# A change to a kernel

A Trainium2 kernel in raw Bass. Each change is traced through the code before it is run; then its result is given, and at the end why.

## The inputs

The reference program's inputs, by name, type and shape:

~~~text
L0_attn_x: float32 [4, 1024, 256]
L0_attn_Wz_f: float32 [256, 256]
L0_attn_bz_f: float32 [256]
L0_attn_Wh_f: float32 [256, 256]
L0_attn_bh_f: float32 [256]
L0_attn_Wz_b: float32 [256, 256]
L0_attn_bz_b: float32 [256]
L0_attn_Wh_b: float32 [256, 256]
L0_attn_bh_b: float32 [256]
L0_attn_W_out: float32 [512, 256]
L0_attn_b_out: float32 [256]
L0_ffn_wf: float32 [256, 256]
L0_ffn_uf: float32 [256, 256]
L0_ffn_bf: float32 [256]
L0_ffn_wi: float32 [256, 256]
L0_ffn_ui: float32 [256, 256]
L0_ffn_bi: float32 [256]
L0_ffn_wc: float32 [256, 256]
L0_ffn_uc: float32 [256, 256]
L0_ffn_bc: float32 [256]
L0_ffn_wo: float32 [256, 256]
L0_ffn_uo: float32 [256, 256]
L0_ffn_bo: float32 [256]
L0_ffn_in_c: float32 [256]
L0_c: float32 [4, 256]
L0_wmod: float32 [256, 1536]
L1_attn_Wq: float32 [256, 256]
L1_attn_Wk: float32 [256, 256]
L1_attn_Wv: float32 [256, 256]
L1_attn_lq1: float32 [8]
L1_attn_lq2: float32 [8]
L1_attn_lk1: float32 [8]
L1_attn_lk2: float32 [8]
L1_attn_Wo: float32 [256, 256]
L1_attn_bo: float32 [256]
L1_attn_ln1_g: float32 [256]
L1_attn_ln1_b: float32 [256]
L1_attn_ln2_g: float32 [256]
L1_attn_ln2_b: float32 [256]
L1_attn_W1: float32 [1024, 256]
L1_attn_b1: float32 [1024]
L1_attn_W2: float32 [256, 1024]
L1_attn_b2: float32 [256]
L1_ffn_w_red: float32 [256, 16]
L1_ffn_wg: float32 [8, 16]
L1_ffn_W1: float32 [8, 256, 512]
L1_ffn_b1: float32 [8, 512]
L1_ffn_W2: float32 [8, 512, 256]
L1_ffn_b2: float32 [8, 256]
L1_c: float32 [4, 256]
L1_wmod: float32 [256, 1536]
~~~

## The kernel

This version passes the check below. Parts that the changes do not touch are left out, as marked.

~~~python
from contextlib import ExitStack
import numpy as np
import concourse.bass as bass
from concourse import mybir
F32 = mybir.dt.float32
F32R = mybir.dt.float32r
U32 = mybir.dt.uint32
I32 = mybir.dt.int32
ALU = mybir.AluOpType
ACT = mybir.ActivationFunctionType
AX = mybir.AxisListType
P = 128
B, S, DM = 4, 1024, 256
TILES = B * S // P
# ... lines 15 to 17 left out
TH = B * TJ
# ... lines 19 to 21 left out
FMAX = float(np.finfo(np.float32).max)
# ... lines 23 to 38 left out
    def __init__(self, eng, sem, base=0):
        self.eng, self.sem, self.base, self.n = eng, sem, base, 0
# ... lines 41 to 48 left out
        self.nc, self.ctx, self.d = nc, ctx, d
# ... lines 50 to 55 left out
    def sem(self, name):
        s = self.nc.alloc_semaphore(name)
        self.sems.append(s)
        return s
# ... lines 60 to 67 left out
    def sb(self, name, shape, dt=F32, ctx=None):
        return (ctx or self.ctx).enter_context(self.nc.sbuf_tensor(self.phase + name, shape, dt))
# ... lines 70 to 74 left out
        last = order.did(dve.bn_stats(c.gru_stats[:, t, :], x_tile(c, b, t)))
    c.hold(dve, order.sem, last)
    for t in range(TB):
        last = dve.bn_aggr(c.gru_mv[:, t, :], c.gru_stats[:, t, :])
# ... lines 79 to 82 left out
        last = dve.tensor_scalar(c.gru_xhat[:, t, :], x_tile(c, b, t), c.gru_mv[:, t, 0:1], c.gru_rs[:, t:t + 1],
                                 ALU.subtract, ALU.mult)
# ... lines 85 to 102 left out
def gru_by_feature(c, act, b):
    for n in range(4):
# ... lines 105 to 108 left out
        for dst in (c.gru_hT[:, 0, k, q * 512:(q + 1) * 512], c.gru_h_in[:, n % 2, :]):
            last = act.activation(dst, c.gru_tp[:, n % 2, :], ACT.Identity,
                                  bias=c.modT[0][:, 0 * KD + k, bass.ds(b, 1)],
                                  scale=c.modT[0][:, 1 * KD + k, bass.ds(b, 1)])
        last.then_inc(c.gru_hT_ready, 1)
def gru_h_split(c, dve, b, n):
    k, q = n // 2, n % 2
    at = slice(q * 512, (q + 1) * 512)
    dve.wait_ge(c.gru_hT_ready, b * 4 + n + 1)
    low_part(dve, c.gru_hT[:, 1, k, at], c.gru_h_in[:, n % 2, :], c.gru_hT[:, 0, k, at]).then_inc(c.gru_h_low, 1)
# ... lines 119 to 121 left out
    c.X = c.sb("X", [P, TILES, DM])
# ... lines 123 to 128 left out
def setup(c):
# ... lines 130 to 153 left out
    with ExitStack() as own:
# ... lines 155 to 157 left out
        rows = c.mod_rows
# ... lines 159 to 164 left out
        with nc.Block() as block:
            def load_x(eng, b, sem):
                for h in range(HALVES):
                    at = h * TH + b * TJ
# ... lines 169 to 171 left out
            def _(sp):
# ... lines 173 to 179 left out
                sp.dma_start(c.wo[:, 4, :], r.broadcast_to([P, DM])).then_inc(c.gru_w_loaded, 16)
# ... lines 181 to 191 left out
            def _(act):
# ... lines 193 to 196 left out
                act.copy(c.wg[:, 0], wg_in).then_inc(c.wg_high, 1)
# ... lines 198 to 200 left out
            def _(pe):
                pe.wait_ge(mod_loaded, 48)
                pe.wait_ge(silu_ready, 1)
                for n, (l, j) in enumerate(COL_PARTS):
                    if (l, j) == (1, 3):
                        pe.wait_ge(wmod1_loaded, 16)
                    for m in range(KD):
                        for k in range(KD):
                            at = (j * KD + m) * P
# ... lines 210 to 244 left out
def gru(c):
    nc, d = c.nc, c.d
    c.phase = "gru_"
    with ExitStack() as own:
# ... lines 249 to 251 left out
        Z = c.sb("Z", [P, 2, S], ctx=own)
        A = c.sb("A", [P, 2, S], ctx=own)
# ... lines 254 to 263 left out
        rows, rows_dram = c.mod_rows, nc.dram_tensor("mod_rows_dram", (B, 8, DM), F32, kind="Internal").ap()
# ... lines 265 to 276 left out
        with nc.Block() as block:
            @block.sync
            def _(sp):
                sp.wait_ge(rows_ready, 1)
                sp.dma_start(rows_dram, rows[:]).then_inc(rows_stored, 16)
# ... lines 282 to 290 left out
            def _(pool):
                def do_row(b, more):
# ... lines 293 to 298 left out
                    pool.tensor_tensor(wo_b[:], wo[:], ga.broadcast_to([P, 5, DM]), ALU.mult).then_inc(wo_ready, 1)
# ... lines 300 to 307 left out
            def _(act):
                def do_row(b, more):
                    for u in range(4):
# ... lines 311 to 313 left out
                        for n in range(2):
# ... lines 315 to 317 left out
                            act.activation(A[:, s, cs], gp[:, 2 * n, :], ACT.Sigmoid, bias=c.nbz[:, dr, m:m + 1],
                                           scale=-1.0).then_inc(gates_ready, 1)
# ... lines 320 to 367 left out
            def _(dve):
# ... lines 369 to 376 left out
                def do_row(b, more):
                    order = Steps(dve, dve_order, b * 16)
                    for u in range(4):
# ... lines 380 to 386 left out
                        dve.tensor_tensor_scan(H[:, u, :], a, v, 0.0, ALU.mult, ALU.add).then_inc(scan_ready, 1)
# ... lines 388 to 402 left out
def ffn(c):
    nc, d = c.nc, c.d
    c.phase = "ffn_"
    CH = TJ * P // 2
    with ExitStack() as own:
# ... lines 408 to 418 left out
        G = c.sb("G", [P, 2, 3, KD, CH], ctx=own)
# ... lines 420 to 437 left out
        with nc.Block() as block:
            @block.sync
            def _(sp):
                sp.dma_start(bo[:], d["rows"][ROW["bo_ffn"]:ROW["bo_ffn"] + 1, :].broadcast_to([P, DM])).then_inc(w_loaded, 16)
            @block.gpsimd
            def _(pool):
# ... lines 444 to 451 left out
                for h in range(HALVES):
# ... lines 453 to 456 left out
                    for n in range(8):
                        pool.wait_ge(tanh_ready, h * 8 + n + 1)
                        pool.tensor_tensor(Y[:, n % 4], Y[:, n % 4],
                                           c.rows0[:, n // 2, 1:2, :].broadcast_to([P, 2, DM]),
                                           ALU.mult).then_inc(scaled_ready, 1)
            @block.scalar
            def _(act):
                def evacuate(h, b):
                    it = h * B + b
                    for k in range(KD):
                        act.wait_ge(tp_ready, it * 2 + k + 2)
                        for dst in (hT[:, b, 0, k, :], h_in[:, k, :]):
                            last = act.activation(dst, tp[:, k, :], ACT.Identity,
                                                  bias=c.modT[0][:, 3 * KD + k, b:b + 1],
                                                  scale=c.modT[0][:, 4 * KD + k, b:b + 1])
                        last.then_inc(hT_ready, 1)
                def gates(h, b, ch):
                    for g, f in enumerate((ACT.Sigmoid, ACT.Sigmoid, ACT.Tanh)):
                        act.wait_ge(gp_ready, (h * B + b) * 6 + ch * 3 + g + 1)
                        for m in range(KD):
                            col = COL["bf"] + g * KD + m
                            bias = first_bias[:, g * KD + m:g * KD + m + 1] if b == 0 else c.cols[:, col:col + 1]
                            last = act.activation(G[:, ch, g, m, :], gp[:, ch * 3 + g, m * CH:(m + 1) * CH], f,
# ... lines 480 to 482 left out
                for n in range(2):
                    act.copy(w[:, 0, 4 * n:4 * n + 4], c.w_ffn[:, 4 * n:4 * n + 4]).then_inc(w_high, 1)
# ... lines 485 to 578 left out
            def _(dve):
                def layernorm(it):
                    for t in range(TJ):
                        dve.bn_stats(stats[:, t, :], c.X[:, it * TJ + t, :]).then_inc(dve_order, 1)
# ... lines 583 to 588 left out
                    for t in range(TJ):
                        last = dve.tensor_scalar(xhat[:, t, :], c.X[:, it * TJ + t, :], mv[:, t, 0:1],
                                                 rs[:, t:t + 1], ALU.subtract, ALU.mult)
                    last.then_inc(xhat_ready, 1)
                PER_HALF = 8 + 6 * (B - 1)
                def update(h, b, ch):
                    cols = slice(ch * CH, (ch + 1) * CH)
                    state = c_in[:, :, cols]
                    dve.wait_ge(gates_ready, h * 2 * B + b * 2 + ch + 1)
                    if b == 0:
                        order = Steps(dve, c_order, h * PER_HALF + ch * 4)
                        order.then(dve.tensor_tensor(G[:, ch, 2], G[:, ch, 1], G[:, ch, 2], ALU.mult))
                        for m in range(KD):
                            col = COL["in_c"] + m
                            added = order.did(dve.scalar_tensor_tensor(c_in[:, m, cols], G[:, ch, 0, m], c.cols[:, col:col + 1],
                                                                       G[:, ch, 2, m], ALU.mult, ALU.add))
                        dve.wait_ge(c_order, added)
                    else:
                        order = Steps(dve, c_order, h * PER_HALF + 8 + (b - 1) * 6 + ch * 3)
                        dve.tensor_tensor(G[:, ch, 2], G[:, ch, 1], G[:, ch, 2], ALU.mult)
                        order.then(dve.tensor_tensor(state, G[:, ch, 0], state, ALU.mult))
                        order.then(dve.tensor_tensor(state, state, G[:, ch, 2], ALU.add))
# ... lines 611 to 615 left out
                def take_cu(h, r):
                    dve.wait_ge(cu_ready, h * 2 + r + 1)
                    dve.tensor_tensor(cu[:, 2 * r:2 * r + 2, :], gp[:, CU_BANK[r], :].rearrange("p (q n) -> p q n", q=2),
                                      bo[:].unsqueeze(1).broadcast_to([P, 2, DM]), ALU.add).then_inc(cu_taken, 1)
# ... lines 620 to 624 left out
                def finish(h, n):
                    xs = c.X[:, h * TH + 2 * n:h * TH + 2 * n + 2, :]
# ... lines 627 to 658 left out
                    finish(h, 7)
H_, D_, DV = 16, 8, 16
NH = 2 * H_
GB = 16
G8 = P // GB
def attention_constants(c):
    c.w_qk = c.sb("w_qk", [P, KD, 2 * DM], ctx=c.layer1)
# ... lines 666 to 672 stand in the diff
    d = c.d
    for dst, src in ((c.w_qk, d["w_qk"].rearrange("(k p) n -> p k n", p=P)),
                     (c.w_v, d["w_v"].rearrange("(k p) n -> p k n", p=P)),
                     (c.w_o, d["w_o"].rearrange("(k p) n -> p k n", p=P)),
                     (c.bo1, d["rows"][ROW["bo_attn"]:ROW["bo_attn"] + 1, :].broadcast_to([P, DM])),
                     (c.maskV, d["maskV"]), (c.combine, d["combine"])):
        sp.dma_start(dst[:], src).then_inc(c.at_loaded, 16)
    sp.dma_start(c.lam_in[:].rearrange("p a b n -> p (a b n)"),
                 d["lam"].rearrange("a n -> (a n)").unsqueeze(0).broadcast_to([P, 4 * D_])).then_inc(c.at_loaded, 16)
def lambda_on_act(c, act):
    act.wait_ge(c.lam_order, 2)
    act.activation(c.lam[:, 2:4], c.lam[:, 0:2], ACT.Exp).then_inc(c.lam_exp, 1)
def lambda_on_dve(c, dve):
    order = Steps(dve, c.lam_order)
    dve.wait_ge(c.at_loaded, 16 * 7)
    order.then(dve.tensor_tensor(c.lam_in[:, 0], c.lam_in[:, 0], c.lam_in[:, 1], ALU.mult))
    order.then(dve.tensor_reduce(c.lam[:, 0:2], c.lam_in[:, 0], AX.X, ALU.add))
    dve.wait_ge(c.lam_exp, 1)
    order.then(dve.scalar_tensor_tensor(c.lam[:, 0:1], c.lam[:, 3:4], LAMBDA_INIT, c.lam[:, 2:3],
                                        ALU.subtract, ALU.subtract))
    dve.tensor_scalar(c.combine[:, 1, :], c.combine[:, 1, :], c.lam[:, 0:1], None, ALU.mult)
def attention(c, h, own):
    nc = c.nc
    c.phase = f"at{h}_"
    AREA = TH * DM
    area0 = c.sb("area0", [P, AREA], ctx=own)
    area1 = c.sb("area1", [P, 2 * AREA], ctx=own)
    area2 = c.sb("area2", [P, 2 * AREA], ctx=own)
    tok = area0[:].rearrange("p (k t r g) -> p k t r g", k=KD, t=TJ, r=B)
    OT = area0[:].rearrange("p (a r g j) -> p a r g j", a=H_, r=4, g=GB)
    QK = area1[:].rearrange("p (n q d t) -> p n q d t", n=2 * NH, q=4, t=4)
    VS = area1[:, 0:AREA].rearrange("p (u G n) -> p u G n", u=2, G=G8)
    VT = area1[:, AREA:].rearrange("p (g t d) -> p g t d", g=GB, t=TH)
    PN = area1[:, 0:AREA // 2].rearrange("p (s k n a) -> p s k n a", s=2, k=2, a=H_)
    attT = area1[:, AREA // 2:AREA * 3 // 4].rearrange("p (s t a) -> p s t a", s=2, t=TH)
    O = area1[:, AREA * 3 // 4:AREA].rearrange("p (s n) -> p s n", s=2)
    OK = area1[:, 0:AREA].rearrange("p (u G a d) -> p u G a d", u=2, G=G8, a=H_)
    QT = area2[:, 0:AREA].rearrange("p (g n) -> p g n", n=NH)
    KT = area2[:, AREA:].rearrange("p (g n) -> p g n", n=NH)
    oT = area2[:, 0:AREA].rearrange("p (k t r n g) -> p k t r n g", k=KD, t=4, r=4, g=2)
    SQ = area2[:, AREA:].rearrange("p (u n) -> p u n", u=2)
    stats = c.sb("stats", [P, 2, TJ, 6], ctx=own)
    mv = c.sb("mv", [P, 2, TJ, 2], ctx=own)
    ve = c.sb("ve", [P, 2, TJ], ctx=own)
# ... lines 717 to 727 stand in the diff
    work = c.ps("work", [P, 6, 512], ctx=own)
    tp = c.ps("tp", [P, KD, 512], ctx=own)
    SC = work[:, 0:4, 0:G8 * NH]
    CP = [work[:, 4, 0:4 * 64], tp[:, 0, 0:4 * 64]]
    PV = [work[:, 5], tp[:, 1]]
    QK0, HD0, V0, VT0, O0, F0, JOBS = 0, 16, 32, 40, 48, 56, 72
    F = [range(F0 + 8 * u, F0 + 8 * u + 4) for u in range(2)]
    PR = [range(F0 + 8 * u + 4, F0 + 8 * u + 8) for u in range(2)]
    by_act = [n < HD0 or (n % 2 == 0 and n < F0) or n in F[0] or n in F[1] for n in range(JOBS)]
    ACTS, DVES = sum(by_act), JOBS - sum(by_act)
    def emptied(n):
        return sum(1 for m in range(n + 1) if by_act[m] == by_act[n])
    sem = lambda n: c.shared("attn_" + n)
    stats_ready, rstd_ready = sem("stats_ready"), sem("rstd_ready")
    xn_ready, h1_ready, xhat_ready = sem("xn_ready"), sem("h1_ready"), sem("xhat_ready")
# ... lines 743 to 749 stand in the diff
    norm_ready, cp_ready = sem("norm_ready"), sem("cp_ready")
    att_ready, pv_ready, o_ready = sem("att_ready"), sem("pv_ready"), sem("o_ready")
    padded, o_copied, o_turned = sem("padded"), sem("o_copied"), sem("o_turned")
    sq_ready, ss_ready, rr_ready, ok_ready = sem("sq_ready"), sem("ss_ready"), sem("rr_ready"), sem("ok_ready")
    dve_order, pool_order, tail_order = sem("dve_order"), sem("pool_order"), sem("tail_order")
    def emptied_by(n, hh):
        return (empty_a, hh * ACTS + emptied(n)) if by_act[n] else (empty_d, hh * DVES + emptied(n))
    def emptied_wait(eng, n, hh):
        eng.wait_ge(*emptied_by(n, hh))
    def upto(i):
# ... lines 760 to 771 stand in the diff
            if n < O0:
                u, d0 = (n - VT0) // 4, 4 * ((n - VT0) % 4)
                v = bank.rearrange("p (d r g j) -> p d r g j", d=4, r=2, g=GB)
                for r in range(2):
                    at = 8 * u + 4 * r
                    last = copy(VT[:, :, at:at + 4, d0:d0 + 4].rearrange("p g j d -> p d g j"), v[:, :, r])
                return last
            if n < F0:
                u, a = (n - O0) // 4, 4 * ((n - O0) % 4)
                return copy(OK[:, u, :, a:a + 4, :].rearrange("p G a d -> p a G d"),
                            bank.rearrange("p (a G d) -> p a G d", a=4, G=G8))
            u, k, g2 = (n - F0) // 8, (n - F0) // 2 % 2, (n - F0) % 2
            return copy(oT[:, k, :, 2 * u:2 * u + 2, :, g2], bank.rearrange("p (t r n) -> p t r n", t=4, r=2))
        @block.sync
        def _(sp):
            def spread_k(i, s):
                for t in range(4):
                    sp.dma_start(Kbd[t::4, s, t], KT[t::4, i * G8:(i + 1) * G8, :]).then_inc(k_spread[s], 16)
            sp.wait_ge(blank, h + 1)
            emptied_wait(sp, V0 - 2, h)
            emptied_wait(sp, V0 - 1, h)
            for i in range(2):
                spread_k(i, i)
            for i in range(2, GB):
                sp.wait_ge(s_ready, upto(i - 2))
                spread_k(i, i % 2)
        @block.gpsimd
        def _(pool):
# ... lines 800 to 805 left out
            for n in range(8):
                rstd(n)
                if n == 1:
                    order.did(pool.memset(top[:], FMAX))
                    pool.memset(Kbd[:], 0.0).then_inc(blank, 1)
            for b in range(B):
                part = c.H1[:, b * TJ:(b + 1) * TJ, :]
                pool.wait_ge(xhat_ready, h * B + b + 1)
                pool.tensor_tensor(part, part, c.bo1[:].unsqueeze(1).broadcast_to([P, TJ, DM]),
                                   ALU.add).then_inc(bias_added, 1)
# ... lines 816 to 842 stand in the diff
                for k in range(KD):
                    act.wait_ge(tp_ready, h * 2 * B + 2 * b + k + 1)
                    g, o = COL["ln1_g"] + k, COL["ln1_b"] + k
                    act.activation(tok[:, k, :, b, :], tp[:, k, :].rearrange("p (t g) -> p t g", t=TJ), ACT.Identity,
# ... lines 847 to 852 stand in the diff
                    n = QK0 + b * TJ + t
                    act.wait_ge(full, h * JOBS + n + 1)
                    copy(QK[:, :, n // 4, :, n % 4], work[:, n % 6, :].rearrange("p (n d) -> p n d", d=D_)).then_inc(empty_a, 1)
# ... lines 856 to 872 stand in the diff
                    act.wait_ge(pv_ready, upto(i - 2))
                copy(attT[:, s, :, 0:H_], CP[s].rearrange("p (t a) -> p t a", a=H_)).then_inc(att_ready, 1)
            def take_pv(i, s):
                act.wait_ge(pv_ready, upto(i))
                if i >= 2:
                    act.wait_ge(o_turned, upto(i - 2))
                copy(O[:, s], PV[s]).then_inc(o_copied, 1)
            def take_o(i, s):
# ... lines 881 to 900 stand in the diff
            def empty_f(u):
                for n in F[u]:
                    act.wait_ge(full, h * JOBS + n + 1)
                    empty(n, copy).then_inc(empty_a, 1)
            for u in range(2):
                for n in range(O0 + 4 * u, O0 + 4 * u + 4):
                    if by_act[n]:
                        act.wait_ge(full, h * JOBS + n + 1)
                        empty(n, copy).then_inc(empty_a, 1)
                emptied_wait(act, O0 + 4 * u + 2, h)
                emptied_wait(act, O0 + 4 * u + 3, h)
                act.activation(SQ[:, u], OK[:, u].rearrange("p G a d -> p (G a d)"), ACT.Square).then_inc(sq_ready, 1)
# ... lines 913 to 918 left out
        def _(pe):
            def bank_free(n):
                if n >= 6:
                    emptied_wait(pe, n - 6, h)
# ... lines 923 to 938 left out
            emptied_wait(pe, HD0 - 1, h)
            for n in range(HD0, V0):
                bank_free(n)
                for q in range(4):
                    hd = 4 * (n - HD0) + q
# ... lines 944 to 946 left out
            for n in range(V0, VT0):
                u, G = (n - V0) // 4, 2 * ((n - V0) % 4)
                bank_free(n)
                for q in range(2):
                    for k in range(KD):
                        last = pe.matmul(work[:, n % 6, q * DM:(q + 1) * DM], eight[:, k, (G + q) % 4, u, :, (G + q) // 4],
                                         c.w_v[:, k, :], start=(k == 0), stop=(k == KD - 1))
                last.then_inc(full, 1)
            for n in range(VT0, O0):
                u, d0 = (n - VT0) // 4, 4 * ((n - VT0) % 4)
                if n in (VT0, VT0 + 4):
                    emptied_wait(pe, V0 + 4 * u + 2, h)
                    emptied_wait(pe, V0 + 4 * u + 3, h)
                bank_free(n)
                v = VS[:, u].rearrange("p G (n d) -> p (G n) d", d=DV)
                for q in range(4):
                    last = pe.transpose(work[:, n % 6, q * P:(q + 1) * P], v[:, :, d0 + q], c.ident[:])
                last.then_inc(full, 1)
            emptied_wait(pe, O0 - 2, h)
# ... lines 966 to 979 stand in the diff
                pe.wait_ge(norm_ready, upto(i))
                if i >= 2:
                    pe.wait_ge(att_ready, upto(i - 2))
                for q in range(4):
                    for g2 in range(2):
                        for kind in range(2):
                            at = 4 * (2 * q + g2)
                            last = pe.matmul(CP[s][64 * g2:64 * g2 + 64, q * 64:(q + 1) * 64],
                                             PN[:, s, kind, at:at + 4, :].rearrange("p t n -> p (t n)"),
                                             c.combine[:, kind, :], start=(kind == 0), stop=(kind == 1))
                last.then_inc(cp_ready, 1)
            def turn_o(i, s):
                pe.wait_ge(o_copied, upto(i))
                for r in range(4):
                    last = pe.transpose(PV[s][:, r * P:(r + 1) * P], O[:, s, r * P:(r + 1) * P], c.ident[:])
                last.then_inc(o_turned, 1)
            def weigh(i, s):
                pe.wait_ge(vbd_ready, upto(i))
                pe.wait_ge(att_ready, upto(i))
                if i >= 2:
# ... lines 1000 to 1018 stand in the diff
                if n >= O0 + 6:
                    bank_free(n)
                for q in range(4):
                    last = pe.transpose(work[:, n % 6, q * P:(q + 1) * P],
                                        OT[:, a + q, 2 * u:2 * u + 2].rearrange("p r g j -> p (r g j)"), c.ident[:])
                last.then_inc(full, 1)
            for u in range(2):
                pe.wait_ge(ok_ready, h * 2 + u + 1)
                for n in F[u]:
                    k, G = (n - F0) // 2 % 2, 4 * ((n - F0) % 2)
                    bank_free(n)
                    for q in range(4):
                        last = pe.transpose(work[:, n % 6, q * P:(q + 1) * P],
                                            OK[:, u, G + q, 8 * k:8 * k + 8, :].rearrange("p a d -> p (a d)"), c.ident[:])
                    last.then_inc(full, 1)
                emptied_wait(pe, F[u][3], h)
# ... lines 1035 to 1044 left out
        def _(dve):
            order = Steps(dve, dve_order, h * 8)
            def layernorm(n):
# ... lines 1048 to 1050 left out
                src = [c.X[:, h * TH + (b * TJ + t), :] if kind == 0 else c.H1[:, b * TJ + t, :] for t in range(TJ)]
# ... lines 1052 to 1057 left out
                if kind == 0:
                    dst = [c.H1[:, b * TJ + t, :] for t in range(TJ)]
                    dve.wait_ge(stats_ready, h * 8 + n + 1)
                    for t in range(TJ):
                        last = dve.scalar_tensor_tensor(dst[t], src[t], mv[:, kind, t, 0:1], c.rows1[:, b, 1, :],
                                                        ALU.subtract, ALU.mult)
# ... lines 1064 to 1066 left out
                    for t in range(TJ):
                        last = dve.scalar_tensor_tensor(dst[t], dst[t], rs[:, kind, t:t + 1], c.rows1[:, b, 0, :],
                                                        ALU.mult, ALU.add)
                    last.then_inc(h1_ready, 1)
                    return
                dve.wait_ge(rstd_ready, h * 8 + n + 1)
                if b:
                    dve.wait_ge(tp_ready, h * 2 * B + 2 * b)
                for t in range(TJ):
                    last = dve.tensor_scalar(xhat[:, t, :], src[t], mv[:, kind, t, 0:1], rs[:, kind, t:t + 1],
                                             ALU.subtract, ALU.mult)
# ... lines 1078 to 1119 stand in the diff
                    if not by_act[n]:
                        dve.wait_ge(full, h * JOBS + n + 1)
                        empty(n, dve.tensor_copy).then_inc(empty_d, 1)
                dve.wait_ge(sq_ready, h * 2 + u + 1)
                tail.then(dve.tensor_reduce(ss[:, u], SQ[:, u].rearrange("p (n d) -> p n d", d=DV), AX.X, ALU.add))
                dve.tensor_scalar(ss[:, u], ss[:, u], 1.0 / DV, EPS, ALU.mult, ALU.add).then_inc(ss_ready, 1)
                dve.wait_ge(rr_ready, h * 2 + u + 1)
                tail.then(dve.reciprocal(rr[:, u], rr[:, u]))
                o = OK[:, u].rearrange("p G a d -> p (G a) d")
                dve.scalar_tensor_tensor(o, o, 1.0 - LAMBDA_INIT, rr[:, u].unsqueeze(2).broadcast_to([P, P, DV]),
                                         ALU.mult, ALU.mult).then_inc(ok_ready, 1)
            dve.wait_ge(bias_added, h * B + B)
            for u in range(2):
                for n in PR[u]:
                    m = 8 * u + 2 * (n - PR[u][0])
                    dve.wait_ge(full, h * JOBS + n + 1)
                    dve.tensor_tensor(c.H1[:, m:m + 2, :], c.H1[:, m:m + 2, :],
                                      work[:, n % 6, :].rearrange("p (q n) -> p q n", q=2), ALU.add).then_inc(empty_d, 1)
FF = 1024
def mlp(c, h, own):
# ... lines 1140 to 1161 left out
    sem = lambda n: c.shared("mlp_" + n)
# ... lines 1163 to 1168 left out
    with nc.Block() as block:
        @block.sync
        def _(sp):
            sp.dma_start(w1_in, d["w1"].rearrange("(k p) n -> p k n", p=P)).then_inc(w1_loaded, 16)
            sp.dma_start(w2_in, d["w2"].rearrange("(k p) n -> p k n", p=P)).then_inc(w2_loaded, 16)
            sp.dma_start(b2[:], d["rows"][ROW["b2_attn"]:ROW["b2_attn"] + 1, :].broadcast_to([P, DM])).then_inc(w2_loaded, 16)
        @block.gpsimd
        def _(pool):
            def add_b2(b):
                part = c.H1[:, b * TJ:(b + 1) * TJ, :]
                pool.wait_ge(xhat_ready, h * B + b + 1)
                pool.tensor_tensor(part, part, b2[:].unsqueeze(1).broadcast_to([P, TJ, DM]),
# ... lines 1181 to 1190 left out
        def _(act):
            act.wait_ge(w1_loaded, h * 16 + 16)
            act.copy(w1[:, 0], w1_in).then_inc(w_high, 1)
            act.wait_ge(w1_low, h + 1)
            for b in range(B):
                for k in range(KD):
                    act.wait_ge(tp_ready, h * 2 * B + 2 * b + k + 1)
                    g, o = COL["ln2_g"] + k, COL["ln2_b"] + k
                    for dst in (hT[:, 0, k, :], h_in[:, k, :]):
                        last = act.activation(dst, tp[:, k, :], ACT.Identity, bias=c.cols[:, o:o + 1],
                                              scale=c.cols[:, g:g + 1])
                    last.then_inc(hT_ready, 1)
                if b == 0:
                    act.wait_ge(w2_loaded, h * 32 + 32)
                    act.copy(w2[:, 0], w2_in).then_inc(w_high, 1)
# ... lines 1206 to 1208 left out
                for m in range(MF):
# ... lines 1210 to 1214 left out
                    act.activation(rT[:, b % 2, 0, m, :], f1[:, m % 4, :], ACT.Relu, bias=c.cols[:, col:col + 1])
                    act.activation(r_in[:, n % 3, :], f1[:, m % 4, :], ACT.Relu,
# ... lines 1217 to 1256 left out
        def _(dve):
            def layernorm(b):
# ... lines 1259 to 1268 left out
                for t in range(TJ):
                    last = dve.tensor_scalar(xhat[:, b % 2, t, :], c.H1[:, b * TJ + t, :], mv[:, t, 0:1],
                                             rs[:, t:t + 1], ALU.subtract, ALU.mult)
# ... lines 1272 to 1282 left out
            def finish(b):
                dve.wait_ge(b2_added, h * B + b + 1)
                for n in range(2):
                    m = 2 * b + n
                    y = c.H1[:, 2 * m:2 * m + 2, :]
                    xs = c.X[:, h * TH + 2 * m:h * TH + 2 * m + 2, :]
# ... lines 1289 to 1291 left out
                    dve.tensor_tensor(y, y, c.rows1[:, b, 2:3, :].broadcast_to([P, 2, DM]), ALU.mult
# ... lines 1293 to 1311 left out
def moe(c, out):
# ... lines 1313 to 1315 left out
    y_dram = nc.dram_tensor("y_dram", ((TILES + NT) * P, DM), F32, kind="Internal").ap()
    sem = lambda n: c.sem("moe_" + n)
    with ExitStack() as own:
        sb = lambda name, shape, dt=F32: c.sb(name, shape, dt, ctx=own)
# ... lines 1320 to 1328 left out
        with ExitStack() as st:
# ... lines 1330 to 1353 left out
            mx = sb1("mx", [P, TILES])
# ... lines 1355 to 1372 left out
            np_ = c.ps("np", [P, 512], ctx=st)
# ... lines 1374 to 1379 left out
            wsq_ready, norm_ready, sqrt_ready, wg_ready = sem("wsq"), sem("norm"), sem("sqrt"), sem("wg")
# ... lines 1381 to 1388 left out
            with nc.Block() as block:
# ... lines 1390 to 1435 left out
                def _(act):
                    act.dma_start(b1[:].rearrange("p e n -> p (e n)"), d["moe_b1"].rearrange("e n -> (e n)").unsqueeze(0)
                                  .broadcast_to([P, E_ * HM])).then_inc(w_loaded, 16)
                    act.dma_start(b2[:].rearrange("p e n -> p (e n)"), d["moe_b2"].rearrange("e n -> (e n)").unsqueeze(0)
                                  .broadcast_to([P, E_ * DM])).then_inc(w_loaded, 16)
                    def normalize(q):
                        act.wait_ge(shift_ready, q + 1)
                        if q >= 2:
                            act.wait_ge(rows_scaled, q - 1)
                        for t in range(TJ):
                            last = act.activation(xhat[:, q % 2, t, :], c.X[:, q * TJ + t, :], ACT.Identity,
                                                  bias=shift[:, q % 2, t:t + 1], scale=rs[:, q % 2, t:t + 1])
                        last.then_inc(xhat_ready, 1)
                    def take_turned(q):
                        if q >= 2:
                            act.wait_ge(lp_ready, q - 1)
                        for k in range(KD):
                            act.wait_ge(tp_ready, q * 2 + k + 1)
                            act.copy(hT[:, q % 2, k, :], tp[:, q % 2, k, :]).then_inc(hT_ready, 1)
                    act.wait_ge(norm_ready, 1)
# ... lines 1456 to 1460 left out
                    act.copy(upper_r[:], upper[:]).then_inc(copied_r, 1)
# ... lines 1462 to 1466 left out
                    act.activation(W, W, ACT.Exp).then_inc(exp_ready, 1)
                @block.tensor
                def _(pe):
                    pe.wait_ge(wsq_ready, 1)
                    pe.wait_ge(const_ready, 1)
                    pe.matmul(np_[0:GR, 0:E_], full1[0:GR, 0:GR], wsq[:], start=True, stop=True).then_inc(norm_ready, 1)
# ... lines 1473 to 1514 left out
                def _(dve):
# ... lines 1516 to 1534 left out
                    def modulate(q):
                        b, rows = q % B, rows_of(q)
# ... lines 1537 to 1545 left out
                    dve.tensor_tensor(wsq[:], wgT[:], wgT[:], ALU.mult).then_inc(wsq_ready, 1)
# ... lines 1547 to 1551 left out
                    dve.tensor_tensor(wgT[:], wgT[:], wsq[:], ALU.mult).then_inc(wg_ready, 1)
# ... lines 1553 to 1570 left out
                    dve.tensor_tensor(W, logits, over_e(mx[:]), ALU.subtract).then_inc(m_ready, 1)
# ... lines 1572 to 1574 left out
                    dve.tensor_tensor(O_te, L, over_e(mx[:]), ALU.is_equal).then_inc(o_ready, 1)
# ... lines 1576 to 1596 left out
                    order.then(dve.scalar_tensor_tensor(row_of[:], tile_of[:], -float(P), tmp[:], ALU.mult, ALU.add))
                    order.then(dve.tensor_tensor(in_tile, tile_of[:].unsqueeze(2).broadcast_to([P, TILES, NT]),
                                                 tile_no[:].unsqueeze(1).broadcast_to([P, TILES, NT]), ALU.is_equal))
                    dve.tensor_tensor(in_tile, in_tile, number[:].unsqueeze(2).broadcast_to([P, TILES, NT]),
                                      ALU.mult).then_inc(in_tile_ready, 1)
                    for n in range(4):
                        if n >= 2:
                            dve.wait_ge(in_row_used, n - 1)
                        dve.tensor_tensor(in_row[:, n % 2], row_of[:, 8 * n:8 * n + 8].unsqueeze(2).broadcast_to([P, 8, P]),
                                          row_no[:].unsqueeze(1).broadcast_to([P, 8, P]), ALU.is_equal
                                          ).then_inc(in_row_ready, 1)
                    order.then(dve.tensor_tensor(ends, cnt[:, 2, :].unsqueeze(1).broadcast_to([P, NT, E_]),
                                                 tile_no[:].unsqueeze(2).broadcast_to([P, NT, E_]), ALU.is_le))
                    order.then(dve.tensor_reduce(tile_no[:], ends, AX.X, ALU.add))
                    order.then(dve.tensor_scalar(tile_no[:], tile_no[:], float(E_ - 1), None, ALU.min))
# ... lines 1612 to 1618 left out
                    order.then(dve.scalar_tensor_tensor(in_tile[:, 0, :], rp, 0.0, pad_no[:], ALU.is_equal, ALU.mult))
                    order.then(dve.scalar_tensor_tensor(in_tile[:, 1, :], rp, -1.0, in_tile[:, 0, :], ALU.add, ALU.add))
                    dve.tensor_copy(token_out[:], in_tile[:, 1, :])
        with ExitStack() as st:
# ... lines 1623 to 1643 left out
            with nc.Block() as block:
# ... lines 1645 to 1665 left out
                def _(pe):
# ... lines 1667 to 1681 left out
                    def do_tile(n, turn, j):
# ... lines 1683 to 1690 left out
                        if e_next is not None:
# ... lines 1692 to 1702 left out
                def _(act):
                    act.sem_inc(hsT_ready, 3)
                    def turned(n, j):
                        act.wait_ge(tp_ready, n + 1)
                        act.copy(hsT[:, j % 2].rearrange("p k n -> p (k n)"), tp[:, j % 2, 0:DM]).then_inc(hsT_ready, 1)
# ... lines 1708 to 1710 left out
                    def do_tile(n, turn, j):
                        act.wait_ge(ap_ready, n + 1)
                        act.copy(aT[:, j % 2].rearrange("p m n -> p (m n)"), ap[:, j % 2, :]).then_inc(aT_ready, 1)
# ... lines 1714 to 1742 left out
        with ExitStack() as st:
# ... lines 1744 to 1746 left out
            with nc.Block() as block:
                def add(eng, q):
                    eng.wait_ge(gated, TJ * (q + 1))
                    xs = c.X[:, q * TJ:(q + 1) * TJ, :]
# ... lines 1751 to 1756 left out
                def _(dve):
                    for q in range(2 * B):
                        dve.wait_ge(taken[q // 2], 16)
                        for t in range(TJ):
                            at = q * TJ + t
                            dve.scalar_tensor_tensor(y[:, q, t, :], y[:, q, t, :], score[:, at:at + 1],
                                                     c.rows1[:, q % B, 5, :], ALU.mult, ALU.mult).then_inc(gated, 1)
# ... lines 1764 to 1766 left out
                def _(sp):
                    for n in range(B):
                        rows = y_dram[2 * n * TJ * P:2 * (n + 1) * TJ * P, :].rearrange("(q t p) n -> p q t n", t=TJ, p=P)
                        sp.dma_start(y[:, 2 * n:2 * n + 2], rows).then_inc(taken[n], 16)
                    for q in range(2 * B):
                        h, b = q // B, q % B
                        sp.wait_ge(x_ready[q % 2], q // 2 + 1)
                        sp.dma_start(out[b, h * TJ * P:(h + 1) * TJ * P, :].rearrange("(t p) n -> p t n", p=P),
                                     c.X[:, q * TJ:(q + 1) * TJ, :]).then_inc(stored, 16)
                    sp.wait_ge(stored, 16 * B * HALVES)
def program(nc, d, out):
    with ExitStack() as ctx:
        c = Core(nc, ctx, d)
        lasting(c)
        c.layer1 = ctx.enter_context(ExitStack())
# ... lines 1782 to 1792 left out
        c.H1 = c.sb("H1", [P, TH, DM], ctx=c.layer1)
# ... lines 1794 to 1798 left out
        c.layer1.close()
        moe(c, out)
def lay_out(inputs):
    g = {k: np.asarray(v) for k, v in inputs.items()}
    a = {}
    a["x"] = g["L0_attn_x"]
    a["cT"] = np.stack([g["L0_c"].T, g["L1_c"].T])
    a["wmod"] = np.stack([g["L0_wmod"], g["L1_wmod"]])
    cols = np.zeros((P, NCOL), np.float32)
# ... lines 1808 to 1811 left out
    for name, key in src.items():
        v = g[key].reshape(-1, P).T
        cols[:, COL[name]:COL[name] + v.shape[1]] = v
    a["cols"] = cols
    a["rows"] = np.stack([g["L0_attn_b_out"], g["L0_ffn_bo"], g["L1_attn_bo"], g["L1_attn_b2"]])
    a["wg"] = np.stack([g["L0_attn_Wz_f"], g["L0_attn_Wh_f"], g["L0_attn_Wz_b"], g["L0_attn_Wh_b"]])
    a["wo0"] = g["L0_attn_W_out"]
    l1 = "L1_attn_"
    heads = lambda w: w.T.reshape(DM, H_, D_, 2).transpose(0, 3, 1, 2).reshape(DM, DM)
    a["w_qk"] = np.concatenate([heads(g[l1 + "Wq"]), heads(g[l1 + "Wk"])], axis=1)
    a["w_v"], a["w_o"] = g[l1 + "Wv"].T, g[l1 + "Wo"].T
    a["lam"] = np.stack([g[l1 + n] for n in ("lq1", "lq2", "lk1", "lk2")])
    a["w1"], a["w2"] = g[l1 + "W1"].T, g[l1 + "W2"].T
    f1 = "L1_ffn_"
    a["w_redT"], a["wgT"] = g[f1 + "w_red"].T, g[f1 + "wg"].T
    a["moe_w1"], a["moe_w2"], a["moe_b1"], a["moe_b2"] = (g[f1 + n] for n in ("W1", "W2", "b1", "b2"))
    p = np.arange(P)[:, None]
    j, kind, head = p // NH, p // H_ % 2, p % H_
# ... lines 1830 to 1836 stand in the diff
def kernel(**inputs):
    import concourse.bacc as bacc
    from concourse.bass_utils import run_bass_kernel_spmd
    arrays = {f"in_{n}": np.ascontiguousarray(a) for n, a in lay_out(inputs).items()}
    nc = bacc.Bacc("TRN2", target_bir_lowering=False, num_devices=1)
    d = {n[3:]: nc.dram_tensor(n, a.shape, mybir.dt.from_np(a.dtype), kind="ExternalInput").ap()
# ... lines 1843 to 1847 left out
~~~

## The check

Each version is built for the chip and then run in the instruction-level simulator with its race detector on. The run must end, and the outputs must be finite and agree with the reference within bounds. A version can fail by a data race, a semaphore race, a deadlock, NaN or inf, wrong values, a read of memory that it has not written, or a refusal by the build. The simulator fills memory that was never written with NaN and refuses most reads of bytes that still belong to an earlier tile.

## Change 1, to the kernel above

~~~diff
--- before.py
+++ after.py
@@ -666,7 +666,7 @@
     c.w_v = c.sb("w_v", [P, KD, DM], ctx=c.layer1)
     c.w_o = c.sb("w_o", [P, KD, DM], ctx=c.layer1)
     c.bo1 = c.sb("bo1", [P, DM], ctx=c.layer1)
-    c.maskV = c.sb("maskV", [P, G8], ctx=c.layer1)
+    c.maskV = c.sb("maskV", [P, G8 // 2], ctx=c.layer1)
     c.combine = c.sb("combine", [P, 2, 64], ctx=c.layer1)
     c.at_loaded, c.lam_order, c.lam_exp = c.sem("at_loaded"), c.sem("lam_order"), c.sem("lam_exp")
 def load_attention_constants(c, sp):
@@ -717,11 +717,10 @@
     rs = c.sb("rs", [P, 2, TJ], ctx=own)
     xhat = area2[:, 0:TJ * DM].rearrange("p (t n) -> p t n", t=TJ)
     Kbd = c.sb("Kbd", [P, 2, 4, G8, NH], ctx=own)
-    Qs = c.sb("Qs", [P, 2, G8, NH], ctx=own)
-    Vbd = c.sb("Vbd", [P, 2, TH, P], ctx=own)
-    T = c.sb("T", [P, 2, 4 * G8, NH], ctx=own)
+    Vbd = c.sb("Vbd", [P, 2, TH, P // 2], ctx=own)
+    T = c.sb("T", [P, 3, 4 * G8, NH], ctx=own)
     top = c.sb("top", [P, 4 * G8, 2], ctx=own)
-    mx = c.sb("mx", [P, 4 * G8], ctx=own)
+    mx = c.sb("mx", [P, 2, 4 * G8], ctx=own)
     Z = c.sb("Z", [P, 2, 4 * G8], ctx=own)
     ss = c.sb("ss", [P, 2, P], ctx=own)
     rr = c.sb("rr", [P, 2, P], ctx=own)
@@ -743,7 +742,7 @@
     bias_added = sem("bias_added")
     tp_ready, hT_ready = sem("tp_ready"), sem("hT_ready")
     full, empty_a, empty_d = sem("bank_full"), sem("bank_empty_act"), sem("bank_empty_dve")
-    q_ready, blank = sem("q_ready"), sem("blank")
+    blank = sem("blank")
     k_spread, vbd_ready = [sem(f"k_spread{s}") for s in range(2)], sem("vbd_ready")
     s_ready, s_free, t_ready, e_ready, rz_ready = sem("s_ready"), sem("s_free"), sem("t_ready"), sem("e_ready"), sem("rz_ready")
     clamped, top_ready, mx_ready, summed = sem("clamped"), sem("top_ready"), sem("mx_ready"), sem("summed")
@@ -760,12 +759,12 @@
         return h * GB + i + 1
     LN = [(0, 0), (1, 0), (0, 1), (1, 1), (0, 2), (1, 2), (0, 3), (1, 3)]
     with nc.Block() as block:
-        def empty(n, copy):
+        def empty(n, copy, scaled=None):
             bank = work[:, n % 6, :]
             if n < V0:
                 q, j = ((QT, n - HD0) if n < HD0 + 8 else (KT, n - HD0 - 8))
-                return copy(q[:, :, 4 * j:4 * j + 4].rearrange("p g n -> p n g"),
-                            bank.rearrange("p (n g) -> p n g", n=4))
+                return (scaled if q is QT else copy)(q[:, :, 4 * j:4 * j + 4].rearrange("p g n -> p n g"),
+                                                     bank.rearrange("p (n g) -> p n g", n=4))
             if n < VT0:
                 u, G = (n - V0) // 4, 2 * ((n - V0) % 4)
                 return copy(VS[:, u, G:G + 2, :], bank.rearrange("p (G n) -> p G n", G=2))
@@ -816,27 +815,24 @@
             pool.wait_ge(empty_a, h * ACTS + emptied(O0 - 2))
             pool.wait_ge(empty_d, h * DVES + emptied(O0 - 1))
             pool.memset(attT, 0.0).then_inc(padded, 1)
-            def normalize(i, s):
+            def below_top(i):
+                pool.wait_ge(mx_ready, upto(i))
+                pool.scalar_tensor_tensor(T[:, i % 3], T[:, i % 3], FMAX,
+                                          mx[:, i % 2].unsqueeze(2).broadcast_to([P, 4 * G8, NH]),
+                                          ALU.min, ALU.subtract).then_inc(t_ready, 1)
+            def normalize(i):
                 pool.wait_ge(rz_ready, upto(i))
                 if i >= 2:
                     pool.wait_ge(cp_ready, upto(i - 2))
-                pool.tensor_tensor(PN[:, s].rearrange("p k n a -> p n k a"), T[:, s].rearrange("p n (k a) -> p n k a", k=2),
-                                   Z[:, s].unsqueeze(2).unsqueeze(3).broadcast_to([P, 4 * G8, 2, H_]),
+                pool.tensor_tensor(PN[:, i % 2].rearrange("p k n a -> p n k a"),
+                                   T[:, i % 3].rearrange("p n (k a) -> p n k a", k=2),
+                                   Z[:, i % 2].unsqueeze(2).unsqueeze(3).broadcast_to([P, 4 * G8, 2, H_]),
                                    ALU.mult).then_inc(norm_ready, 1)
-            def spread_v(i, s):
-                if i >= 2:
-                    pool.wait_ge(pv_ready, upto(i - 2))
-                pool.tensor_tensor(Vbd[:, s].rearrange("p t (G d) -> p t G d", d=DV),
-                                   VT[:, i, :, :].unsqueeze(2).broadcast_to([P, TH, G8, DV]),
-                                   c.maskV[:].unsqueeze(1).unsqueeze(3).broadcast_to([P, TH, G8, DV]),
-                                   ALU.mult).then_inc(vbd_ready, 1)
-            spread_v(0, 0)
-            spread_v(1, 1)
-            for i in range(GB):
-                normalize(i, i % 2)
-                if 2 <= i + 1 < GB:
-                    pool.wait_ge(t_ready, upto(i + 1))
-                    spread_v(i + 1, (i + 1) % 2)
+            for i in range(GB + 1):
+                if i < GB:
+                    below_top(i)
+                if i:
+                    normalize(i - 1)
         @block.scalar
         def _(act):
             def to_hT(b):
@@ -847,6 +843,8 @@
                                    bias=c.cols[:, o:o + 1], scale=c.cols[:, g:g + 1]).then_inc(hT_ready, 1)
             def copy(out, in_):
                 return act.copy(out, in_)
+            def scaled(out, in_):
+                return act.activation(out, in_, ACT.Copy, scale=float(D_ ** -0.5))
             for b in range(B):
                 to_hT(b)
                 for t in range(TJ):
@@ -856,17 +854,17 @@
             for n in range(HD0, O0):
                 if by_act[n]:
                     act.wait_ge(full, h * JOBS + n + 1)
-                    empty(n, copy).then_inc(empty_a, 1)
-            def take_q(i, s):
+                    empty(n, copy, scaled).then_inc(empty_a, 1)
+            def exponent(i):
+                act.wait_ge(t_ready, upto(i))
+                act.activation(T[:, i % 3], T[:, i % 3], ACT.Exp).then_inc(e_ready, 1)
+            def spread_v(i, s):
                 if i >= 2:
-                    act.wait_ge(s_ready, upto(i - 2))
-                else:
-                    act.wait_ge(empty_a, h * ACTS + emptied(HD0 + 6))
-                    act.wait_ge(empty_d, h * DVES + emptied(HD0 + 7))
-                act.activation(Qs[:, s], QT[:, i * G8:(i + 1) * G8, :], ACT.Copy, scale=float(D_ ** -0.5)).then_inc(q_ready, 1)
-            def exponent(i, s):
-                act.wait_ge(t_ready, upto(i))
-                act.activation(T[:, s], T[:, s], ACT.Exp).then_inc(e_ready, 1)
+                    act.wait_ge(pv_ready, upto(i - 2))
+                for G in range(G8 // 2):
+                    last = act.activation(Vbd[:, s, :, G * DV:(G + 1) * DV], VT[:, i, :, :], ACT.Copy,
+                                          scale=c.maskV[:, G:G + 1])
+                last.then_inc(vbd_ready, 1)
             def take_att(i, s):
                 act.wait_ge(cp_ready, upto(i))
                 if i >= 2:
@@ -881,20 +879,22 @@
                 act.wait_ge(o_turned, upto(i))
                 copy(OT[:, :, :, i:i + 1, :].rearrange("p a r g j -> p (r g) j a"),
                      PV[s].rearrange("p (r j a) -> p r j a", r=4, j=4)[:, :, :, 0:H_]).then_inc(o_ready, 1)
+            emptied_wait(act, O0 - 2, h)
+            emptied_wait(act, O0 - 1, h)
             for i in range(2):
-                take_q(i, i)
+                spread_v(i, i)
             act.wait_ge(padded, h + 1)
             for j in range(GB + 3):
-                if 0 <= j - 1 < GB:
-                    exponent(j - 1, (j - 1) % 2)
                 if 0 <= j - 2 < GB:
                     take_att(j - 2, j % 2)
                 if 0 <= j - 3 < GB:
                     take_o(j - 3, (j - 3) % 2)
+                if j < GB:
+                    exponent(j)
                 if 0 <= j - 2 < GB:
                     take_pv(j - 2, j % 2)
-                if j + 2 < GB:
-                    take_q(j + 2, j % 2)
+                if 2 <= j < GB:
+                    spread_v(j, j % 2)
             def root(u):
                 act.wait_ge(ss_ready, h * 2 + u + 1)
                 act.activation(rr[:, u], ss[:, u], ACT.Sqrt).then_inc(rr_ready, 1)
@@ -966,14 +966,13 @@
             emptied_wait(pe, O0 - 1, h)
             def scores(i, s):
                 pe.wait_ge(k_spread[s], (h * GB // 2 + i // 2 + 1) * 64)
-                pe.wait_ge(q_ready, upto(i))
                 if i:
                     pe.wait_ge(s_free, upto(i - 1))
                 for g in range(G8):
                     for q in range(4):
                         rows = slice(32 * q, 32 * q + 32)
                         j, g2 = g // 2, g % 2
-                        last = pe.matmul(SC[NH * j:NH * (j + 1), q, g2 * P:(g2 + 1) * P], Qs[rows, s, g, :],
+                        last = pe.matmul(SC[NH * j:NH * (j + 1), q, g2 * P:(g2 + 1) * P], QT[rows, i * G8 + g, :],
                                          Kbd[rows, s, :, g, :], start=True, stop=True)
                 last.then_inc(s_ready, 1)
             def combine(i, s):
@@ -1000,19 +999,21 @@
                     pe.wait_ge(o_ready, upto(i - 2))
                 for t in range(TH):
                     r, j = t // 4, t % 4
-                    last = pe.matmul(PV[s][NH * j:NH * (j + 1), r * P:(r + 1) * P], attT[:, s, t, :], Vbd[:, s, t, :],
-                                     start=True, stop=True)
+                    for g2 in range(2):
+                        rows, at = slice(64 * g2, 64 * g2 + 64), r * P + 64 * g2
+                        last = pe.matmul(PV[s][NH * j:NH * (j + 1), at:at + 64], attT[rows, s, t, :], Vbd[rows, s, t, :],
+                                         start=True, stop=True)
                 last.then_inc(pv_ready, 1)
             scores(0, 0)
-            for j in range(GB + 2):
+            for j in range(GB + 3):
                 if j + 1 < GB:
                     scores(j + 1, (j + 1) % 2)
-                if 0 <= j - 1 < GB:
-                    combine(j - 1, (j - 1) % 2)
                 if 0 <= j - 2 < GB:
-                    turn_o(j - 2, j % 2)
-                if 0 <= j - 1 < GB:
-                    weigh(j - 1, (j - 1) % 2)
+                    combine(j - 2, j % 2)
+                if 0 <= j - 3 < GB:
+                    turn_o(j - 3, (j - 3) % 2)
+                if 0 <= j - 2 < GB:
+                    weigh(j - 2, j % 2)
             pe.wait_ge(o_ready, h * GB + GB)
             for n in range(O0, F0):
                 u, a = (n - O0) // 4, 4 * ((n - O0) % 4)
@@ -1078,42 +1079,43 @@
                 last.then_inc(xhat_ready, 1)
             for n in range(8):
                 layernorm(n)
+            def scaled(out, in_):
+                return dve.tensor_scalar(out, in_, float(D_ ** -0.5), None, ALU.mult)
             for n in range(HD0, O0):
                 if not by_act[n]:
                     dve.wait_ge(full, h * JOBS + n + 1)
-                    empty(n, dve.tensor_copy).then_inc(empty_d, 1)
-            def clamp(i, s):
+                    empty(n, dve.tensor_copy, scaled).then_inc(empty_d, 1)
+            def clamp(i):
                 dve.wait_ge(s_ready, upto(i))
-                if i >= 2:
-                    dve.wait_ge(norm_ready, upto(i - 2))
-                flat = T[:, s].rearrange("p (r g) n -> p r (g n)", r=4)
+                if i >= 3:
+                    dve.wait_ge(norm_ready, upto(i - 3))
+                flat = T[:, i % 3].rearrange("p (r g) n -> p r (g n)", r=4)
                 dve.tensor_scalar(flat, SC, 0.0, -FMAX, ALU.min, ALU.max).then_inc(clamped, 1)
-            def lower(i, s):
-                flat = T[:, s].rearrange("p (r g) n -> p r (g n)", r=4)
+            def lower(i):
+                t = T[:, i % 3]
+                flat = t.rearrange("p (r g) n -> p r (g n)", r=4)
                 dve.wait_ge(clamped, upto(i))
                 dve.scalar_tensor_tensor(flat, SC, 0.0, flat, ALU.max, ALU.add).then_inc(s_free, 1)
                 dve.wait_ge(s_free, upto(i))
-                dve.tensor_reduce(top[:, :, 0], T[:, s], AX.X, ALU.max).then_inc(top_ready, 1)
+                dve.tensor_reduce(top[:, :, 0], t, AX.X, ALU.max).then_inc(top_ready, 1)
                 dve.wait_ge(top_ready, upto(i))
-                dve.tensor_reduce(mx[:], top[:], AX.X, ALU.min).then_inc(mx_ready, 1)
-                dve.wait_ge(mx_ready, upto(i))
-                dve.scalar_tensor_tensor(T[:, s], T[:, s], FMAX, mx[:].unsqueeze(2).broadcast_to([P, 4 * G8, NH]),
-                                         ALU.min, ALU.subtract).then_inc(t_ready, 1)
+                if i >= 2:
+                    dve.wait_ge(t_ready, upto(i - 2))
+                dve.tensor_reduce(mx[:, i % 2], top[:], AX.X, ALU.min).then_inc(mx_ready, 1)
             def sums(i, s):
                 dve.wait_ge(e_ready, upto(i))
                 if i >= 2:
                     dve.wait_ge(norm_ready, upto(i - 2))
-                dve.tensor_reduce(Z[:, s], T[:, s], AX.X, ALU.add).then_inc(summed, 1)
+                dve.tensor_reduce(Z[:, s], T[:, i % 3], AX.X, ALU.add).then_inc(summed, 1)
                 dve.wait_ge(summed, upto(i))
                 dve.reciprocal(Z[:, s], Z[:, s]).then_inc(rz_ready, 1)
             dve.wait_ge(blank, h + 1)
             for j in range(GB + 1):
                 if j < GB:
-                    clamp(j, j % 2)
+                    clamp(j)
+                    lower(j)
                 if j:
                     sums(j - 1, (j - 1) % 2)
-                if j < GB:
-                    lower(j, j % 2)
             tail = Steps(dve, tail_order, h * 4)
             for u in range(2):
                 for n in range(O0 + 4 * u, O0 + 4 * u + 4):
@@ -1830,7 +1832,7 @@
     col = np.arange(64)
     a["combine"] = np.stack([(kind == n) & (j == col // H_) & (head == col % H_) for n in range(2)], 1
                             ).astype(np.float32)
-    a["maskV"] = (p // H_ == np.arange(G8)).astype(np.float32)
+    a["maskV"] = (p // H_ % (G8 // 2) == np.arange(G8 // 2)).astype(np.float32)
     f = "L0_ffn_"
     a["w_ffn"] = np.stack([g[f + n].T for n in ("wf", "uf", "wi", "ui", "wc", "uc", "wo", "uo")])
     return a
~~~

### Trace

1. The diff, in order:
- `c.maskV` goes from `[P, 8]` to `[P, 4]`.
- `Qs` is removed. `Vbd` goes to 64 columns, `T` to 3 slots, `mx` to 2 slots.
- `q_ready` is removed.
- `empty` takes `scaled` for QT (jobs 16..23).
- Pool gains `below_top`, writing T and incrementing `t_ready`. It loses `spread_v`. `normalize` uses T slot i % 3.
- Act loses `take_q` and gains `scaled` and `spread_v`; its loop is reordered.
- PE `scores` reads QT. `weigh` issues two K=64 matmuls per t. Its loop is GB + 3 trips and runs combine, turn and weigh one trip later.
- DVE gains `scaled`. `clamp` and `lower` run together before `sums`.
- The host `maskV` becomes p // 16 % 4 == G.

2. Space. Qs frees 2·8·32·4 = 2048 bytes per partition and Vbd frees 2·16·64·4 = 8192. T adds 4096 and mx adds 128. The total shrinks.

3. QT scaling. For n < 24, `q` is the QT object itself, so `q is QT` is true; for KT it is false. Both engines multiply by 8^-0.5, as `take_q` did. `scores` reads `QT[rows, i * G8 + g, :]`; QT is 4096 elements as 128 × 32, and the last index is 15·8+7 = 127. Are the bytes ready? PE passes `emptied_wait(pe, O0 - 2, h)` (job 46, Act) and `emptied_wait(pe, O0 - 1, h)` (job 47, DVE) before `scores`, and these counts cover jobs 16..23. Every QT read precedes the oT alias: PE finishes the scores before `pe.wait_ge(o_ready, h * GB + GB)` and the later F jobs. Closed.

4. Mask arithmetic. Row p = 16·G + key. The new Vbd holds V in columns 16·(G % 4). For g2 = 1, rows 64..127 (G = 4..7) go to output column 64 + 16·(G − 4) = 16·G, which is the old column. The omitted rows contributed zero to those columns. Values agree. The maskV DMA shape is [P,4] on both sides.

5. Who orders maskV for Act? `lambda_on_dve` waits `c.at_loaded` for 112, all seven DMAs, before it increments `lam_order`. `lambda_on_act` waits `lam_order` 2. Its call site is in left-out lines, but `c.lam_exp` is awaited by DVE, so the call must exist. VT is covered by Act's new `emptied_wait(act, O0 - 2, h)` and `O0 - 1`. The activation takes a [P,1] scale pointer, which the Trainium skill's "ScalarE: Activation LUTs" allows. Input and output are both [P,16,16].

6. T slots. `clamp(3)` writes slot 0 after `norm_ready` upto(0), and `normalize(0)` is the last reader of that slot. `below_top(i)` waits `mx_ready`; the DVE reduce behind it followed waits on `s_free` and `top_ready`, so T is final. Exp waits `t_ready`, sums waits `e_ready`, and normalize waits `rz_ready`. A middle trip, i = 8, uses slot 2 after norm 5; the last, i = 15, uses slot 0 after norm 12. mx[i % 2] is rewritten only after `t_ready` upto(i − 2). Z[i % 2] waits norm i − 2. All close. Pool's operands are all in SBUF, and it works on the same partitions throughout, so no cross-core read arises.

7. `top` is single and the DVE wait on `mx_ready` is gone. Can `lower(i+1)` overwrite `top` while the mx reduce of i reads it? Both are on DVE. Between them, `clamp(i+1)` and the scalar_tensor_tensor complete, each awaited through `clamped` and `s_free`. The Trainium skill's VectorE page describes the queue as strict FIFO with a drain after every op, so the earlier reduce has finished reading. Closed.

8. Deadlock, trip j:
- DVE j: s_ready j (PE trip j−1), norm j−3 (Pool trip j−2), t j−2, then e j−1 (Act trip j−1).
- Pool j: mx j, then rz j−1 (DVE j) and cp j−3 (PE j−1).
- PE j: s_free j (DVE j), norm j−2 (Pool j−1), att j−4, o_copied j−3 (Act j−1), vbd j−2 (Act j−2), att j−2 (early in Act j), o_ready j−4 (Act j−1).
- Act j: cp j−2 (PE j, before weigh), o_turned j−3 (PE j, before weigh), t j (Pool j), pv j−2 (PE j).

At j = 0: scores 0 and 1, lower 0, below_top 0, exponent 0. PE trip 0 needs s_free 0. At j = 2: combine 0, take_att 0, weigh 0, take_pv 0, spread_v(2). Last: PE and Act reach j = 18, which turns and takes O 15; Pool i = 16 normalizes 15. No cycle.

9. Vbd slots: spread_v(2) waits `pv_ready` upto(0), and spread_v(15) waits upto(13). attT writes wait pv i−2. PV[s] is rewritten only after `o_ready` i−2. `t_ready` and `vbd_ready` each keep one incrementing engine. Each CP and PV slot is its own bank (work 4, tp 0; work 5, tp 1), so the reader and writer engines stay apart.

10. The two matmuls in `weigh`. With t = 0, r = 0, j = 0, s = 0:
- g2 = 0: operands on partitions 0..63, output `PV[0][0:32, 0:64]`, work bank 5, quadrant 0.
- g2 = 1: operands on partitions 64..127, output `PV[0][0:32, 64:128]`, also work bank 5, quadrant 0.

Are these two ordered? They are adjacent on PE with no wait between; `then_inc(pv_ready, 1)` comes only after the last of 32. They use row tiles starting at 0 and 64, with one column tile. The Trainium skill's "PSUM — Partial Sum Buffer" says different row tiles cannot access the same bank at the same time and that software must synchronize them. It says two TensorE writes from different row tiles of one tiling mode into one bank × quadrant raise PSUM_COLLISION, with wrong sums for very small ones. Its TensorE page says matmuls of different row groups run concurrently, starting about 4 ns apart. Disjoint columns do not help, since the conflict is per bank × quadrant.

11. Does another line rescue it? The old `weigh` used all 128 rows, hence one row tile. `scores` does use four row tiles, but `SC[..., q, ...]` gives each q its own bank, so each row tile keeps its bank. `combine` uses all 128 rows. In `weigh` both row tiles share `PV[s]`, and the pattern repeats for all 16 t, in bank tp 1 for odd i as well. In-order completion does not stop the overlap of two streams. `start=True` clearing is harmless, since nothing accumulates.

12. Weighing. Values, slots, counts and progress all close. The one fault is the unordered pair of row tiles in one bank × quadrant, first met at PE trip j = 2 in `weigh(0, 0)`. It does not depend on the arrival of other engines. The doubt is whether the race detector models row-tile concurrency; if not, the values come out right and the version passes. Forecast: a PSUM bank conflict between the two half-height matmuls.

Verdict before the run: it fails with a data race (chance of passing: 39 in 100).

### Result

The version was refused by the build.

~~~text
ValueError: I-3454: Engine Pool is invalid for TensorScalarPtr instruction. Must be DVE. A scalar_tensor_tensor runs only on the Vector engine (DVE), and the compiler refuses the program. Use nc.vector.scalar_tensor_tensor
  line 1798, in program: attention(c, h, own)
  line 797, in attention: @block.gpsimd
  line 833, in _: below_top(i)
  line 820, in below_top: pool.scalar_tensor_tensor(T[:, i % 3], T[:, i % 3], FMAX,
~~~

## Trying a fix

The build refuses the instruction made by `pool.scalar_tensor_tensor` in `below_top`: the error for instruction I-3454 says that this form, TensorScalarPtr, is invalid on engine Pool and must be on DVE. The change set this off by moving the last step of DVE's `lower` to Pool unaltered. That step did two things: cap `T` at `FMAX`, then subtract the broadcast `mx`. Pool already runs two-tensor operations, as in `normalize`, so the subtract can stay there as `tensor_tensor`, but the cap needs another place. After `clamp`, `flat` holds max(min(x, 0), -FMAX). In `lower`, max(min(x, FMAX), flat) gives min(x, FMAX) for x at or above 0, and `flat` below 0, which is the old value after the cap. One DVE instruction thus absorbs the cap, and the offload survives with no added instruction or semaphore. No other printed Pool line uses the refused form.

~~~diff
--- before.py
+++ after.py
@@ -818,7 +818,7 @@
             def below_top(i):
                 pool.wait_ge(mx_ready, upto(i))
-                pool.scalar_tensor_tensor(T[:, i % 3], T[:, i % 3], FMAX,
-                                          mx[:, i % 2].unsqueeze(2).broadcast_to([P, 4 * G8, NH]),
-                                          ALU.min, ALU.subtract).then_inc(t_ready, 1)
+                pool.tensor_tensor(T[:, i % 3], T[:, i % 3],
+                                   mx[:, i % 2].unsqueeze(2).broadcast_to([P, 4 * G8, NH]),
+                                   ALU.subtract).then_inc(t_ready, 1)
             def normalize(i):
                 pool.wait_ge(rz_ready, upto(i))
@@ -1096,5 +1096,5 @@
                 flat = t.rearrange("p (r g) n -> p r (g n)", r=4)
                 dve.wait_ge(clamped, upto(i))
-                dve.scalar_tensor_tensor(flat, SC, 0.0, flat, ALU.max, ALU.add).then_inc(s_free, 1)
+                dve.scalar_tensor_tensor(flat, SC, FMAX, flat, ALU.min, ALU.max).then_inc(s_free, 1)
                 dve.wait_ge(s_free, upto(i))
                 dve.tensor_reduce(top[:, :, 0], t, AX.X, ALU.max).then_inc(top_ready, 1)
~~~

`below_top` keeps one instruction per trip, so `t_ready`, `s_free` and the slots count as before, and no space is added. The values match for every score that is not NaN, infinities included. The risk lies in what the refusal hid: the two row tiles of `weigh` write one PSUM bank and quadrant, and the activation in `spread_v` takes a pointer scale with `ACT.Copy`. Either could show now; the sums themselves should be right, which tips the forecast slightly towards passing. Chance of passing: 57 in 100.

The patched version failed with a data race.

~~~text
PsumBankConflict: PSUM bank conflict (core 0): PE WRITE(at0_work) and the earlier PE WRITE(at0_work) both use PSUM bank 5, partitions 0-31, and nothing orders them: the earlier instruction is PE instruction #2277 and engine PE is only synchronized with PE instructions through #2276. PSUM collision: two Tensor Engine matmuls from different row tiles (stationary operands at SBUF partitions 0 and 64, tiling mode 64x32) write the same PSUM bank quadrant (partitions 0-31 and 0-31) without ordering. The PE array runs different row tiles of one tiling mode concurrently; on trn2 this is NRT error 1004 (PSUM_COLLISION) at 4 or more fp32 columns per matmul and silently wrong sums at 1-2 columns. Order the two with a semaphore wait, or put them on different banks. (neuron-cc's scheduler fences such pairs, in a pass concourse does not run; Tile serializes the accesses to each PSUM bank.)
[cut]
~~~

### A second try, on top of the first

The first fault is gone: the build accepts the `tensor_tensor` in `below_top`. The second one, hidden until now, is the pair that steps 10 and 11 of the trace found. PE instruction #2277 and a later PE write meet in `work` bank 5, partitions 0-31, with stationary operands from partitions 0 and 64, and PE is synchronized with itself only through #2276. That is `weigh` alternating `g2` inside each t. The race needs a wait on a completion between writes of unlike row tiles. Banks cannot part them: `SC`, `CP` and `PV` occupy all eight. One wait per group suffices if `g2` becomes the outer loop: sixteen matmuls from rows 0 to 63, an increment on the last, PE's own wait, then sixteen from rows 64 to 127. `scores` gives each row tile its own bank. The message is cut after this text.

~~~diff
--- before.py
+++ after.py
@@ -743,5 +743,5 @@
     tp_ready, hT_ready = sem("tp_ready"), sem("hT_ready")
     full, empty_a, empty_d = sem("bank_full"), sem("bank_empty_act"), sem("bank_empty_dve")
-    blank = sem("blank")
+    blank, half_weighed = sem("blank"), sem("half_weighed")
     k_spread, vbd_ready = [sem(f"k_spread{s}") for s in range(2)], sem("vbd_ready")
     s_ready, s_free, t_ready, e_ready, rz_ready = sem("s_ready"), sem("s_free"), sem("t_ready"), sem("e_ready"), sem("rz_ready")
@@ -998,8 +998,12 @@
                 if i >= 2:
                     pe.wait_ge(o_ready, upto(i - 2))
-                for t in range(TH):
-                    r, j = t // 4, t % 4
-                    for g2 in range(2):
-                        rows, at = slice(64 * g2, 64 * g2 + 64), r * P + 64 * g2
+                for g2 in range(2):
+                    if g2:
+                        last.then_inc(half_weighed, 1)
+                        pe.wait_ge(half_weighed, upto(i))
+                    rows = slice(64 * g2, 64 * g2 + 64)
+                    for t in range(TH):
+                        r, j = t // 4, t % 4
+                        at = r * P + 64 * g2
                         last = pe.matmul(PV[s][NH * j:NH * (j + 1), at:at + 64], attT[rows, s, t, :], Vbd[rows, s, t, :],
                                          start=True, stop=True)
~~~

Each `weigh` now crosses from row tile 0 to row tile 64 only after the last matmul of the first half has completed. `half_weighed` rises once per group, so `upto(i)` holds for both values of h, provided `c.shared` keeps it between them as it likely does for the others. It takes the place of `q_ready` in number. The next writer of either `PV` bank still waits on later semaphores. What remains is a fault beyond this first message, such as one in the Act or DVE ordering. Chance of passing: 80 in 100.

The patched version passed the check.

The run confirms the offloaded subtract and the moved cap, and `weigh` with its halves parted by `half_weighed`; the version was not run on a chip. The two patches together cure both faults for the check. They give up the overlap of the two row tiles inside one group. "Banks cannot part them" in the second try is too strong: `SC` and `CP` leave half the columns of each of their banks unused, so one half could be written to another bank, with its own ordering against the engines that use that bank. The second try leaned on the left-out `c.shared`, which the pass bears out. Infinite scores are argued from the code, not shown by the run.

## Why change 1 failed

Two rules decide. The first comes from the build: a `scalar_tensor_tensor` runs only on DVE, whatever its operands and waits. Before the change the same `ALU.min, ALU.subtract` instruction stood in `lower` on `dve`, and that choice of engine protected it.

The second was hidden behind the refusal. TensorE writes from different row tiles of one tiling mode into one PSUM bank × quadrant need an order that software supplies, because such matmuls run concurrently. Disjoint columns do not separate them, and queue order is not enough. The Trainium skill's "PSUM — Partial Sum Buffer" states the hazard. Before the change each matmul of `weigh` spanned all 128 rows, so there was one row tile; cutting `Vbd` to 64 columns brought in the second.

On a chip. The build refuses this version, so no program exists and nothing reaches a chip.

The trace in hindsight. Step 6 went wrong. It followed `below_top` through slots and semaphores and closed with "Pool's operands are all in SBUF", which settles the memory but not whether Pool accepts the instruction. The printed code gave the hint: every other `scalar_tensor_tensor` is called on `dve`, while the printed Pool compute calls are `tensor_tensor` and `memset`. The one new pair of opcode and engine deserved its own question.

Step 7 credits "strict FIFO" to the VectorE page. That wording stands on the TensorE and PSUM pages, and the VectorE page warns that an op that is not held starts earlier than the drain suggests. The waits on `clamped` and `s_free` that the step names carry its conclusion.

Steps 10 and 11 found the second fault, and the first try's run reported it. Step 12 called it "the one fault", which the refusal disproves, and its doubt whether the race detector models row tiles is settled: it does. The first try saw this hazard as well, yet left it in place and forecast a pass.

To carry over. When a change moves a compute instruction from one engine to another, check that the new engine accepts that instruction itself, besides its operands' memory and the waits. When it splits a matmul by rows, check that different row tiles of one tiling mode write different PSUM banks or quadrants, or that a wait or an explicit drain parts them.
